# A change to a kernel

A Trainium2 kernel in raw Bass. Each change is traced through the code before it is run; then its result is given, and at the end why.

## The inputs

From the reference program:

~~~python
kernel_name = 'mk_adj_ffn_d1_adj_r2_12a894'
_drawn_inputs = setup_inputs
def setup_inputs(seed: int=0):
    np.random.seed(seed)
    _w = jnp.asarray
    def _rec_inputs():
        import jax
        import jax.numpy as jnp
        _gk = jax.random.key(seed)
        x = -0.0005207 + 1.001 * jax.random.normal(jax.random.fold_in(_gk, 1), (4096, 128), jnp.float32)
        _a = jax.random.bernoulli(jax.random.fold_in(_gk, 2), 0.00195312, (4096, 4096))
        _af = _a.astype(jnp.float32)
        adj = _af
        return (x, adj)
    x, adj = _rec_inputs()
    def _L0_gnn_setup():
        import jax, jax.numpy as jnp
        import numpy as np
        N, M, D = (4096, 4096, 128)
        GAMMA = 0.1
        NEG = -9000000000000000.0
        XAVIER_GAIN = 1.414
        key = jax.random.key(seed)
        k1, k2, k3, k4, k5 = jax.random.split(key, 5)
        input1 = jax.random.normal(k1, (N, D), dtype=jnp.float32)
        input2 = jax.random.normal(k2, (M, D), dtype=jnp.float32)
        adj = (jax.random.uniform(k3, (N, M)) < 0.004).astype(jnp.float32)
        std = XAVIER_GAIN * float(np.sqrt(2.0 / (D + 1)))
        a1 = jax.random.normal(k4, (D, 1), dtype=jnp.float32) * std
        a2 = jax.random.normal(k5, (D, 1), dtype=jnp.float32) * std
        return {'input1': input1, 'input2': input2, 'adj': adj, 'a1': a1, 'a2': a2}
    _L0_gnn_all = _L0_gnn_setup()
    _L0_gnn_in = {k: v for k, v in _L0_gnn_all.items() if k in ('input2', 'a1', 'a2')}
    del _L0_gnn_all
    def _L0_ffn_setup():
        import jax, jax.numpy as jnp
        import numpy as np
        IN_CH = 128
        OUT_CH = 128
        key = jax.random.key(seed)
        kx, kw, kb = jax.random.split(key, 3)
        x = jax.random.normal(kx, (8, 2048, IN_CH), dtype=jnp.float32)
        bound = 1.0 / np.sqrt(IN_CH)
        weight = jax.random.uniform(kw, (OUT_CH, IN_CH), dtype=jnp.float32, minval=-bound, maxval=bound)
        bias = jax.random.uniform(kb, (OUT_CH,), dtype=jnp.float32, minval=-bound, maxval=bound)
        return {'x': x, 'weight': weight, 'bias': bias}
    _L0_ffn_all = _L0_ffn_setup()
    _L0_ffn_in = {k: v for k, v in _L0_ffn_all.items() if k in ('weight', 'bias')}
    del _L0_ffn_all
    return {'x': x, 'adj': adj, 'L0_gnn_input2': _L0_gnn_in['input2'], 'L0_gnn_a1': _L0_gnn_in['a1'], 'L0_gnn_a2': _L0_gnn_in['a2'], 'L0_ffn_weight': _L0_ffn_in['weight'], 'L0_ffn_bias': _L0_ffn_in['bias']}
def setup_inputs(seed=0):
    import zlib
    import numpy as np
    out = dict(_drawn_inputs(seed))
    spreads = {}
    factors = {'L0_ffn_bias': 3.466}
    for name, (base, spread) in spreads.items():
        noise = np.random.default_rng([zlib.crc32(name.encode()), seed]).standard_normal(out[name].shape)
        drawn = base * np.exp(spread * noise) if base else spread * noise
        out[name] = jnp.asarray(drawn.astype(out[name].dtype))
    for name, factor in factors.items():
        out[name] = (out[name] * factor).astype(out[name].dtype)
    return out
~~~

## The kernel

This version passes the check below. Parts that the changes do not touch are left out, as marked.

~~~python
from contextlib import ExitStack
from math import log
import concourse.bass as bass
from concourse import mybir
ALU = mybir.AluOpType
ACT = mybir.ActivationFunctionType
AX = mybir.AxisListType
F32 = mybir.dt.float32
F16 = mybir.dt.float16
I32 = mybir.dt.int32
BF16 = mybir.dt.bfloat16
P = 128
N, M, D = 4096, 4096, 128
TILES = 2
CHUNK = TILES * P
CHUNKS = N // CHUNK
JT = M // P
QUARTERS = 4
# ... lines 19 to 26 left out
STEEP = -1e30
TINY = 1e-30
EPI = 7
# ... lines 30 to 39 left out
def gnn_ffn(nc, x, adj, in2, a_pair, w_t, bias, s1_rows, out):
    with ExitStack() as ctx:
        def sb(name, shape, dt):
            return ctx.enter_context(nc.sbuf_tensor(name, shape, dt))
        def ps(name, shape, dt):
            return ctx.enter_context(nc.psum_tensor(name, shape, dt))
        def sem(name):
            return ctx.enter_context(nc.semaphore(name))
# ... lines 48 to 62 left out
        late = sb("late", [P, 5, TILES * D], F32)
        xn = late[:, 0, :].rearrange("p (t d) -> p t d", d=D)
        xn_t = late[:, 1, :]
        x1_bias = late[:, 2, :].rearrange("p (t d) -> p t d", d=D)
        o_buf = [late[:, 3 + b, :] for b in range(2)]
        product_out = plus[0][:, :, :].rearrange("p a b -> p (a b)").bitcast(F32)
        a1_bc = sb("a1_bc", [P, D], F32)
        a2_bc = minus[0][:, 0, :].bitcast(F32)
        bias_bc = sb("bias_bc", [P, D], F32)
# ... lines 72 to 78 stand in the diff
        s2_max = sb("s2_max", [P, 1], F32)
        top = sb("top", [P, 1], F32)
# ... lines 81 to 103 left out
        deg = [[sb(f"deg{b}_{t}", [P, 1], F32) for t in range(TILES)] for b in range(AHEAD)]
        x1 = [sb(f"x1_{b}", [P, TILES, D], F32) for b in range(2)]
# ... lines 106 to 112 stand in the diff
        acc_y = [ps(f"acc_y{t}", [P, 512], F32) for t in range(TILES)]
        acc_u = [ps(f"acc_u{t}", [P, 512], F32) for t in range(TILES)]
        acc_v = [ps(f"acc_v{t}", [P, 512], F32) for t in range(TILES)]
# ... lines 116 to 118 left out
        xnt_ps = turned[:, 0:CHUNK]
        ffn_ps = small[:, 0:CHUNK]
        spread_ps = small[:, CHUNK:2 * CHUNK]
        a_row = late[0:1, 0, :]
        a_ps = turned[:, 0:2 * D]
        last_ps = [small[:, 0:P], acc_u[0][:, 0:P]]
# ... lines 125 to 129 left out
        gen_e = [halves[q // 2][:, q % 2, :] for q in range(QUARTERS)]
        halves_m = [as_f32(minus[0]), as_f32(minus[1])]
        gen_mask = [halves_m[q // 2][:, q % 2, :] for q in range(QUARTERS)]
        gen_in2 = weights[0][:, :].bitcast(F32).rearrange(
            "p (t d) -> p t d", d=WC)
        gen_max = weights[2][:, :].bitcast(F32)[:, 0:QUARTERS * CHUNK]
# ... lines 136 to 146 stand in the diff
        s1_stored = [sem(f"s1_stored{b}") for b in range(2)]
        s1_spread = sem("s1_spread")
# ... lines 149 to 155 stand in the diff
        range_ops = sem("range_ops")
        outside_summed = sem("outside_summed")
# ... lines 158 to 168 left out
        smax_turned = sem("smax_turned")
        top_ready = sem("top_ready")
# ... lines 171 to 193 left out
        epi_step = sem("epi_step")
# ... lines 195 to 197 left out
        tile_left = sem("tile_left")
# ... lines 199 to 205 stand in the diff
        x1b_ready = sem("x1b_ready")
        out_ready = sem("out_ready")
        def cols(tile):
            return slice(tile * P, (tile + 1) * P)
# ... lines 210 to 218 left out
        def inner(c):
            return c >= 1
# ... lines 221 to 234 left out
        def _(sp):
            def load_x(n, b):
                sp.wait_ge(pre_scaled, n - 1)
                sp.wait_ge(y_left, 2 * n - 2)
                sp.dma_start(x_in[b][:, :, :], x[n]).then_inc(x_landed[b], 16)
            def store_s1(n, b):
                if n < SPREAD:
                    sp.wait_ge(s1_ready, n + 1)
                    sp.dma_start(s1_rows[n:n + 1, :], s1_bc[b][0:1, :]).then_inc(s1_stored[b], 16)
                else:
                    sp.wait_ge(pre_pool, PRE * n + 3)
                    sp.dma_start(s1_rows[n].rearrange("(p t) -> p t", t=TILES), pre_s1[b][:, :]).then_inc(s1_stored[b], 16)
            def load_s1(n, b):
                sp.wait_ge(s1_stored[b], landed(n, b))
                sp.wait_ge(steep_done, 4 * n - 4)
                sp.dma_start(s1_bc[b][:, :], s1_rows[n].partition_broadcast(P)).then_inc(s1_landed[b], 16)
            sp.dma_start(a_row, a_pair.unsqueeze(0)).then_inc(a_landed, 16)
# ... lines 252 to 257 stand in the diff
            sp.wait_ge(adj_landed[2][0], 16)
            load_x(2, 0)
            store_s1(1, 1)
            for c in range(CHUNKS):
                b = c % 2
                if c + 2 < CHUNKS and c + 2 >= SPREAD:
                    store_s1(c + 2, b)
# ... lines 265 to 272 stand in the diff
                if c + 2 < CHUNKS:
# ... lines 274 to 277 left out
            sp.wait_ge(out_ready, CHUNKS - 1)
            sp.dma_start(out[CHUNKS - 2], o_buf[CHUNKS % 2]).then_inc(out_stored[CHUNKS % 2], 16)
            last = (CHUNKS - 1) % 2
            for t in range(TILES):
                sp.wait_ge(out_ready, CHUNKS + t)
                sp.dma_start(out[CHUNKS - 1][:, cols(t)], o_buf[last][:, cols(t)]).then_inc(out_stored[last], 16)
            def stores_done():
                for b in range(2):
                    sp.wait_ge(out_stored[b], 16 * CHUNKS // 2 + (16 if b == last else 0))
                for b in range(2):
                    sp.wait_ge(s1_stored[b], 16 * CHUNKS // 2)
            with sp.If(range_left(sp) != 0):
                stores_done()
                sp.dma_start(gen_in2[:, :, 0:D], in2.rearrange("p q j d -> p (q j) d")).then_inc(gen_weights, 16)
                with sp.Fori(0, CHUNKS) as n:
                    for q in range(QUARTERS):
                        sp.dma_start(stage[:, q, :], adj[n, q]).then_inc(gen_loaded, 16)
                    sp.dma_start(s1_bc[0][:, :], s1_rows[n].partition_broadcast(P)).then_inc(gen_loaded, 16)
                    sp.dma_start(x_in[0][:, :, :], x[n]).then_inc(gen_loaded, 16)
                    sp.wait_ge(gen_step, GEN * n + GEN)
                    sp.dma_start(out[n], o_buf[0]).then_inc(gen_stored, 16)
                    wait_apart(sp, gen_stored, 16 * n + 16)
            stores_done()
        @block.gpsimd
        def _(pool):
            nc.gpsimd.memset(ident[:, :], 0.0).then_inc(ident_zeroed, 1)
# ... lines 304 to 306 left out
            nc.gpsimd.affine_select(out=ident[:, :], in_=ident[:, :], compare_op=ALU.not_equal, fill=1.0,
                                    base=0, pattern=[[-1, P]], channel_multiplier=1).then_inc(consts_ready, 1)
# ... lines 309 to 313 left out
            def row_sums(n, b):
                wait_apart(pool, pre_moments, TILES * (n + 1))
                nc.gpsimd.tensor_scalar(pre_var[:, :], pre_mv[:, :, 1], EPS, None,
                                        ALU.add).then_inc(pre_pool, 1)
# ... lines 318 to 329 left out
            def factors(n, b, first):
# ... lines 331 to 333 left out
                nc.gpsimd.tensor_scalar(pre_h[:, :], pre_s1[b][:, :], g_col[:, 0:1], None,
                                        ALU.add).then_inc(pre_pool, 1)
# ... lines 336 to 339 left out
                                        ALU.mult, ALU.min).then_inc(pre_pool, 1)
# ... lines 341 to 356 stand in the diff
                    last_add = nc.gpsimd.tensor_tensor(x1_bias[:, t, :], x1[b][:, t, :], bias_bc[:, :], ALU.add)
                last_add.then_inc(x1b_ready, 1)
            def factor_columns():
# ... lines 360 to 368 left out
                nc.gpsimd.tensor_tensor(b_rest[:, :], b_lifted[:, :], w_u[:, :, 0, D],
                                        ALU.subtract).then_inc(lifted, 1)
                nc.gpsimd.tensor_tensor(w_v[:, :, 1, D], d_lifted[:, :], w_v[:, :, 0, D],
                                        ALU.subtract).then_inc(factor_cols, 1)
# ... lines 373 to 376 left out
            load_adj(0, (0,))
# ... lines 378 to 395 stand in the diff
                    post_bias(c - 1, 1 - b)
# ... lines 397 to 402 left out
            def last_rstd(n, t):
                wait_apart(pool, post_moments, TILES * n + t + 1)
# ... lines 405 to 411 stand in the diff
                nc.gpsimd.tensor_tensor(x1_bias[:, t, :], x1[b][:, t, :], bias_bc[:, :], ALU.add)\
                    .then_inc(x1b_ready, 1)
            last = CHUNKS - 1
            last_rstd(last, 0)
            pool.wait_ge(out_ready, last)
            last_bias(last, 0, last % 2)
            last_bias(last, 1, last % 2)
            last_rstd(last, 1)
            with pool.If(range_left(pool) != 0):
                with pool.Fori(0, CHUNKS) as n:
                    wait_apart(pool, gen_step, GEN * n + 23)
# ... lines 423 to 429 stand in the diff
            def sign_tests(n, q, b):
# ... lines 431 to 433 left out
                for k in range(QJ):
                    jt = q * QJ + k
                    ins = nc.scalar.activation(steep[:, h, k, :].rearrange("q (t p) -> q t p", t=TILES), s1_tiles[b],
                                               ACT.Relu,
                                               bias=steep_s2[:, jt:jt + 1], scale=STEEP)
                ins.then_inc(steep_done, 1)
            def exps(n, b):
                act.wait_ge(pre_pool, PRE * (n + 1))
                if n >= 2:
                    act.wait_ge(tile_left, 2 * n - 2)
# ... lines 444 to 449 left out
            def copy_spread(n, b):
# ... lines 451 to 455 left out
                nc.scalar.activation(s1_tiles[b], spread_ps.rearrange("q (t p) -> q t p", t=TILES), ACT.Copy).then_inc(s1_ready, 1)
            def copy_turned(n):
                act.wait_ge(xn_turned, n + 1)
                if inner(n):
                    act.wait_ge(ffn_done, n)
                nc.scalar.activation(xn_t, xnt_ps, ACT.Copy).then_inc(xnt_ready, 1)
            act.wait_ge(a_spread, 1)
            nc.scalar.activation(a1_bc[:, :], a_ps[:, 0:D], ACT.Copy).then_inc(a_ready, 1)
            nc.scalar.activation(a2_bc, a_ps[:, D:2 * D], ACT.Copy).then_inc(a_ready, 1)
            for q in range(QUARTERS):
                act.wait_ge(in2_landed[q], 16)
                nc.scalar.activation(w_y[:, q * QJ:(q + 1) * QJ, 0, 0:D], in2_f[:, q * QJ:(q + 1) * QJ, :],
                                     ACT.Copy, scale=WSCALE).then_inc(wy_high, 1)
            def high_u(q):
                act.wait_ge(u_val, q + 1)
                nc.scalar.activation(w_u[:, q * QJ:(q + 1) * QJ, 0, 0:D], val_u[q % 2], ACT.Copy,
                                     scale=1.0 / LOSCALE).then_inc(u_high, 1)
            def high_v(q):
                act.wait_ge(v_val, q + 1)
                nc.scalar.activation(w_v[:, q * QJ:(q + 1) * QJ, 0, 0:D], val_v[q % 2], ACT.Copy,
                                     scale=WSCALE).then_inc(v_high, 1)
            def value_v(q):
                if q >= 2:
                    act.wait_ge(v_low, q - 1)
                for k in range(QJ):
                    jt = q * QJ + k
                    ins = nc.scalar.activation(val_v[q % 2][:, k, :], in2_f[:, jt, :], ACT.Copy,
                                               scale=bd[:, 1, jt:jt + 1])
                ins.then_inc(v_val, 1)
            copy_spread(0, 0)
# ... lines 486 to 491 stand in the diff
            value_v(0)
# ... lines 493 to 538 left out
            for t in range(TILES):
                act.wait_ge(xn_turned, CHUNKS + t)
                if t == 0:
                    act.wait_ge(ffn_done, CHUNKS - 1)
                nc.scalar.activation(xn_t[:, cols(t)], xnt_ps[:, cols(t)], ACT.Copy).then_inc(xnt_ready, 1)
            with act.If(range_left(act) != 0):
                with act.Fori(0, CHUNKS) as n:
                    act.wait_ge(gen_step, GEN * n + 14)
                    for q in range(QUARTERS):
                        ins = nc.scalar.activation(gen_e[q], gen_e[q], ACT.Exp)
                    ins.then_inc(gen_step, 1)
# ... lines 550 to 560 stand in the diff
                if n >= 1:
                    pe.wait_ge(s1_ready, n)
                    pe.wait_ge(y_left, 2)
                if n >= 4:
                    pe.wait_ge(out_ready, n - 3)
                for t in range(TILES):
                    ins = nc.tensor.matmul(spread_ps[:, cols(t)], pre_s1[b][:, t:t + 1].to_broadcast([P, P]),
                                           ident[:, :], start=True, stop=True)
                ins.then_inc(s1_spread, 1)
            def linear(n):
                pe.wait_ge(xnt_ready, n + 1)
                pe.wait_ge(s1_ready, min(n + 4, SPREAD))
                if inner(n):
                    pe.wait_ge(out_ready, n)
                if n == RANGE_AT:
                    pe.wait_ge(range_step, 5)
# ... lines 577 to 583 stand in the diff
                for jt in range(q * QJ, (q + 1) * QJ):
                    ins = nc.tensor.matmul(acc[:, 0:width], left[:, jt, cols(t)],
# ... lines 586 to 588 left out
            def pair(acc, left, right, q, width=2 * WC):
                ends = [None] * TILES
                for k in range(QJ):
                    for t in range(TILES):
                        jt = q * QJ + (k + t * QJ // 2) % QJ
                        ends[t] = nc.tensor.matmul(acc[t][:, 0:width], left[:, jt, cols(t)],
                                                   right[:, jt, :, :].rearrange("p a b -> p (a b)")[:, 0:width],
                                                   start=(q == 0 and k == 0),
                                                   stop=(q == QUARTERS - 1 and k == QJ - 1))
# ... lines 598 to 624 left out
            def y_tile(n, t, q):
                if q == 0:
                    pe.wait_ge(y_left, 2 * n + t - 1)
                pe.wait_ge(adj_landed[n % BUFS][q], adj_in(n, n % BUFS))
                ins = quarter(acc_y[t], adj_b[n % BUFS], w_y, t, q, WC + D)
                if q == QUARTERS - 1:
                    ins.then_inc(y_done, 1)
# ... lines 632 to 642 left out
            def masked_quarter(n, q):
# ... lines 644 to 646 left out
                if n and q == 0:
                    for t in range(TILES):
                        pe.wait_ge(tile_left, t + 1)
# ... lines 650 to 658 left out
                ends = pair(acc_v, minus[n], w_v, q)
                if q == QUARTERS - 1:
                    for ins in ends:
                        ins.then_inc(tile_done, 1)
            def warm(count):
                for _ in range(count):
                    nc.tensor.matmul(acc_v[0][:, 0:P], ident[:, :], ones[:, :], start=True, stop=True)
            pe.wait_ge(consts_ready, 1)
# ... lines 667 to 670 left out
            warm(6)
            pe.wait_ge(wy_ready, 1)
# ... lines 673 to 678 stand in the diff
                pe.wait_ge(wy_ready, q + 1)
                y_quarter(0, q)
            y_quarter(1, 0)
            pe.wait_ge(g_ready, 1)
            pe.wait_ge(factor_cols, 2)
            masked_quarter(0, 0)
            y_quarter(1, 1)
            y_quarter(1, 2)
            y_quarter(1, 3)
# ... lines 688 to 695 left out
            for q in range(QUARTERS):
                y_quarter(3, q)
            spread(2, 0)
            def slot(c, f):
                b = f % 2
                if not inner(c):
                    return
                if not ahead(c, 1):
# ... lines 704 to 722 stand in the diff
                    both(0, b, c)
                    if y_chunk(c) is None:
                        turn(c - 1)
                    pe.wait_ge(tile_left, 2 * c)
# ... lines 727 to 729 left out
                    if y_chunk(c) is not None:
                        turn(c - 1)
                if y_chunk(c) == CHUNKS - 1:
                    for q in range(QUARTERS):
                        y_tile(CHUNKS - 1, 0, q)
# ... lines 735 to 761 stand in the diff
                with pe.Fori(0, CHUNKS) as n:
                    pe.wait_ge(gen_step, GEN * n + 8)
                    for t in range(TILES):
                        ins = nc.tensor.transpose(turned[:, cols(t)], gen_max[:, cols(t)], ident[:, :])
                    ins.then_inc(gen_step, 1)
                    pe.wait_ge(gen_step, GEN * n + 11)
                    nc.tensor.matmul(small[:, 0:CHUNK], ones[:, :], late[:, 0, :],
                                     start=True, stop=True).then_inc(gen_step, 1)
                    pe.wait_ge(gen_step, GEN * n + 15)
                    for acc, left in ((acc_u, gen_e), (acc_y, [stage[:, q, :] for q in range(QUARTERS)])):
# ... lines 772 to 787 left out
        def _(dve):
# ... lines 789 to 805 left out
            def masks(n, q, b, f):
# ... lines 807 to 812 left out
                nc.vector.tensor_tensor(minus[b][:, qs, :], adj_b[f][:, qs, :], plus[b][:, qs, :],
                                        ALU.subtract).then_inc(minus_ready, 1)
            def linear_part(n, t, b):
# ... lines 816 to 821 left out
                if n >= AHEAD:
                    dve.wait_ge(tile_left, g + 1 - 2 * AHEAD)
                nc.vector.scalar_tensor_tensor(out=lin2[n % AHEAD][t][:, :], in0=acc[:, WC:WC + D], scalar=y_scale,
                                               in1=x_in[b][:, t, :], op0=ALU.mult,
                                               op1=ALU.add).then_inc(lin_step, 1)
# ... lines 827 to 829 left out
                nc.vector.scalar_tensor_tensor(out=lin2[n % AHEAD][t][:, :], in0=acc[:, 0:D], scalar=y_scale,
                                               in1=lin2[n % AHEAD][t][:, :], op0=ALU.mult,
                                               op1=ALU.add).then_inc(y_left, 1)
            def epilogue(n, t, b):
                g = 2 * n + t
                def after(step):
                    dve.wait_ge(epi_step, EPI * g + step)
                dve.wait_ge(num_ready, g + 1)
                nc.vector.scalar_tensor_tensor(out=num2[t][:, :], in0=acc_u[t][:, WC:2 * WC],
                                               scalar=ac[b][:, 1, t:t + 1], in1=num[t][:, :],
                                               op0=ALU.mult, op1=ALU.add).then_inc(epi_step, 1)
                after(1)
                dve.wait_ge(tile_done, g + 1)
                nc.vector.scalar_tensor_tensor(out=num[t][:, :], in0=acc_v[t][:, 0:WC],
                                               scalar=ac[b][:, 2, t:t + 1], in1=num2[t][:, :],
                                               op0=ALU.mult, op1=ALU.add).then_inc(epi_step, 1)
                after(2)
                nc.vector.scalar_tensor_tensor(out=num2[t][:, :], in0=acc_v[t][:, WC:2 * WC],
                                               scalar=ac[b][:, 2, t:t + 1], in1=num[t][:, :],
                                               op0=ALU.mult, op1=ALU.add).then_inc(epi_step, 1)
                after(3)
                nc.vector.tensor_scalar(zc[t][:, 0:1], num2[t][:, D:WC], TINY, None, ALU.max).then_inc(epi_step, 1)
                after(4)
                nc.vector.reciprocal(zc[t][:, 1:2], zc[t][:, 0:1]).then_inc(epi_step, 1)
                after(5)
# ... lines 855 to 860 stand in the diff
                after(7)
                nc.vector.bn_stats(post_st[:, t, :], x1[b][:, t, :]).then_inc(tile_left, 1)
            def last_numerator(n, b):
                g = 2 * n + 1
                def after(step):
                    dve.wait_ge(epi_step, EPI * g + step)
                dve.wait_ge(num_ready, g + 1)
                nc.vector.scalar_tensor_tensor(out=num2[1][:, :], in0=acc_u[1][:, WC:2 * WC],
                                               scalar=ac[b][:, 1, 1:2], in1=num[1][:, :],
                                               op0=ALU.mult, op1=ALU.add).then_inc(epi_step, 1)
                after(1)
                dve.wait_ge(tile_done, g + 1)
                nc.vector.scalar_tensor_tensor(out=num[1][:, :], in0=acc_v[1][:, 0:WC],
                                               scalar=ac[b][:, 2, 1:2], in1=num2[1][:, :],
                                               op0=ALU.mult, op1=ALU.add).then_inc(epi_step, 1)
                after(2)
                nc.vector.scalar_tensor_tensor(out=num2[1][:, :], in0=acc_v[1][:, WC:2 * WC],
                                               scalar=ac[b][:, 2, 1:2], in1=num[1][:, :],
                                               op0=ALU.mult, op1=ALU.add).then_inc(epi_step, 1)
                after(3)
                nc.vector.tensor_scalar(zc[1][:, 0:1], num2[1][:, D:WC], TINY, None, ALU.max).then_inc(epi_step, 1)
                after(4)
                nc.vector.reciprocal(zc[1][:, 1:2], zc[1][:, 0:1]).then_inc(epi_step, 1)
                after(5)
                nc.vector.tensor_scalar(num[1][:, 0:D], num2[1][:, 0:D], zc[1][:, 1:2], GAMMA,
                                        ALU.mult, ALU.mult).then_inc(epi_step, 1)
            def last_sum(n, b):
# ... lines 888 to 891 left out
                nc.vector.scalar_tensor_tensor(out=lin[:, :], in0=acc_y[1][:, WC:WC + D], scalar=y_scale,
                                               in1=x_in[b][:, 1, :], op0=ALU.mult, op1=ALU.add).then_inc(lin_step, 1)
                nc.vector.tensor_copy(deg[n % AHEAD][1][:, :], acc_y[1][:, D:WC]).then_inc(lin_step, 1)
                dve.wait_ge(lin_step, 2 * g + 1)
                nc.vector.scalar_tensor_tensor(out=lin[:, :], in0=acc_y[1][:, 0:D], scalar=y_scale,
                                               in1=lin[:, :], op0=ALU.mult, op1=ALU.add).then_inc(y_left, 1)
                dve.wait_ge(epi_step, EPI * g + 6)
                dve.wait_ge(y_left, g + 1)
                dve.wait_ge(lin_step, 2 * g + 2)
                nc.vector.scalar_tensor_tensor(out=x1[b][:, 1, :], in0=num[1][:, 0:D],
                                               scalar=deg[n % AHEAD][1][:, 0:1],
                                               in1=lin[:, :], op0=ALU.mult, op1=ALU.add).then_inc(epi_step, 1)
                dve.wait_ge(epi_step, EPI * g + 7)
                nc.vector.bn_stats(post_st[:, 1, :], x1[b][:, 1, :]).then_inc(tile_left, 1)
            def post_start(n):
                if inner(n):
                    wait_apart(dve, post_pool, 2 * n)
# ... lines 909 to 923 stand in the diff
                if n >= 2:
                    dve.wait_ge(out_stored[b], 16 * (n // 2))
# ... lines 926 to 933 stand in the diff
                if q < QUARTERS - 1:
                    return
                nc.vector.tensor_scalar(range_col[:, 0:1], g_col[:, 0:1], S2_RANGE, None, ALU.subtract)
                nc.vector.tensor_reduce(range_col[:, 1:2], s2[:, :], AX.X, ALU.min).then_inc(range_ops, 1)
                dve.wait_ge(range_step, QUARTERS)
# ... lines 939 to 954 left out
            def low_y(q):
                qs = slice(q * QJ, (q + 1) * QJ)
                dve.wait_ge(wy_high, q + 1)
                nc.vector.scalar_tensor_tensor(out=w_y[:, qs, 1, 0:D], in0=in2_f[:, qs, :], scalar=WSCALE,
                                               in1=w_y[:, qs, 0, 0:D], op0=ALU.mult,
                                               op1=ALU.subtract).then_inc(wy_ready, 1)
# ... lines 961 to 982 left out
            def low_u(q):
# ... lines 984 to 986 left out
                nc.vector.scalar_tensor_tensor(out=w_u[:, qs, 1, 0:D], in0=w_u[:, qs, 0, 0:D], scalar=-LOSCALE,
                                               in1=val_u[q % 2], op0=ALU.mult, op1=ALU.add).then_inc(u_low, 1)
            def low_v(q):
# ... lines 990 to 992 left out
                nc.vector.scalar_tensor_tensor(out=w_v[:, qs, 1, 0:D], in0=val_v[q % 2], scalar=WSCALE,
                                               in1=w_v[:, qs, 0, 0:D], op0=ALU.mult,
                                               op1=ALU.subtract).then_inc(v_low, 1)
            dve.wait_ge(s2_ready, QUARTERS)
# ... lines 997 to 1004 left out
            nc.vector.tensor_scalar(bd_arg[:, 0, :], s2[:, :], g_col[:, 0:1], None,
                                    ALU.subtract).then_inc(bd_arg_ready, 1)
            nc.vector.tensor_scalar(bd_arg[:, 1, :], s2[:, :], g_col[:, 0:1], SLOPE,
                                    ALU.subtract, ALU.mult).then_inc(bd_arg_ready, 1)
# ... lines 1009 to 1032 left out
            def slot(c, f):
                b = f % 2
                if inner(c) and ahead(c, 2):
                    pre_start(c + 2, b)
                if inner(c) and y_chunk(c - 1) is not None:
                    for t in range(TILES if ahead(c, 2) else 1):
                        linear_part(y_chunk(c - 1), t, y_chunk(c - 1) % 2)
# ... lines 1040 to 1046 stand in the diff
                    for t in range(TILES):
                        linear_part(2, t, 0)
                    masks(1, 0, 1, 1)
                if not inner(c):
                    pre_start(2, 0)
                if c >= RANGE_FROM and c < RANGE_FROM + QUARTERS:
                    range_check(c - RANGE_FROM)
# ... lines 1054 to 1060 stand in the diff
                    last_moments(c, 1)
                    last_finish(c, 0, b)
# ... lines 1063 to 1074 left out
            def last_moments(n, t):
                if t == 0:
# ... lines 1077 to 1088 stand in the diff
                if t == 0:
# ... lines 1090 to 1096 stand in the diff
                dve.wait_ge(gen_weights, 16)
                nc.vector.memset(gen_in2[:, :, D:WC], 1.0).then_inc(gen_ones, 1)
                with dve.Fori(0, CHUNKS) as n:
                    quarters = range(QUARTERS)
# ... lines 1101 to 1103 left out
                    for jt in range(JT):
                        k = (jt % QJ) * CHUNK
                        ins = nc.vector.tensor_scalar(gen_e[jt // QJ][:, k:k + CHUNK].rearrange("q (t p) -> q t p", t=TILES),
                                                      s1_tiles[0],
                                                      s2[:, jt:jt + 1], None, ALU.add)
# ... lines 1109 to 1164 left out
                    for t in range(TILES):
                        ins = nc.vector.scalar_tensor_tensor(out=lin2[0][t][:, :], in0=acc_y[t][:, 0:D],
                                                             scalar=1.0 - GAMMA, in1=x_in[0][:, t, :],
                                                             op0=ALU.mult, op1=ALU.add)
                    ins.then_inc(gen_step, 1)
                    after(20)
                    for t in range(TILES):
                        ins = nc.vector.scalar_tensor_tensor(out=x1[0][:, t, :], in0=acc_u[t][:, 0:D],
                                                             scalar=zc[t][:, 2:3], in1=lin2[0][t][:, :],
                                                             op0=ALU.mult, op1=ALU.add)
                    ins.then_inc(gen_step, 1)
                    after(21)
                    for t in range(TILES):
                        ins = nc.vector.bn_stats(post_st[:, t, :], x1[0][:, t, :])
                    ins.then_inc(gen_step, 1)
                    wait_apart(dve, gen_step, GEN * n + 22)
                    for t in range(TILES):
                        ins = nc.vector.bn_aggr(post_mv[:, t, :], post_st[:, t, :])
                    ins.then_inc(gen_step, 1)
# ... lines 1184 to 1190 stand in the diff
                    after(29)
                    for t in range(TILES):
                        ins = nc.vector.tensor_tensor(x1_bias[:, t, :], x1[0][:, t, :], bias_bc[:, :], ALU.add)
                    ins.then_inc(gen_step, 1)
                    after(30)
                    nc.vector.tensor_tensor(o_buf[0], ffn_ps, late[:, 2, :],
                                            ALU.add).then_inc(gen_step, 1)
def kernel(x, adj, L0_gnn_input2, L0_gnn_a1, L0_gnn_a2, L0_ffn_weight, L0_ffn_bias):
# ... lines 1199 to 1201 left out
    adj_tiles = np.ascontiguousarray(
        np.asarray(adj).reshape(CHUNKS, P, TILES, P, QUARTERS, QJ).transpose(0, 4, 3, 5, 2, 1)
    ).reshape(CHUNKS, QUARTERS, P, QJ * CHUNK)
# ... lines 1205 to 1219 left out
~~~

## The check

Each version is built for the chip and then run in the instruction-level simulator with its race detector on. The run must end, and the outputs must be finite and agree with the reference within bounds. A version can fail by a data race, a semaphore race, a deadlock, NaN or inf, wrong values, a read of memory that it has not written, or a refusal by the build. The simulator fills memory that was never written with NaN and refuses most reads of bytes that still belong to an earlier tile. The race detector takes semaphore waits and drains, with what follows from them, as order. Queue order serves between TensorE's matmuls and transposes, except in the row-tile case below; on another engine it does not order a compute instruction's write after an earlier compute instruction's read, whatever the distance. It also counts as data races, when nothing orders them, two engines on one PSUM bank and 32-partition quadrant, reads included; two matmuls from different row tiles of one tiling mode into one bank and quadrant; and two Pool instructions in which different Q7 cores both read or both write the same 16 partitions, the cores being counted from each operand's start partition. A wait on an engine's compute instruction covers its earlier compute instructions. Most reads of SBUF or PSUM bytes last written under another tensor's name are refused, padding included.

## Change 1, to the kernel above

~~~diff
--- before.py
+++ after.py
@@ -72,7 +72,8 @@
         wt_sb = sb("wt_sb", [P, D], F32)
         ident = sb("ident", [P, P], F32)
         ones = sb("ones", [P, P], F32)
-        minus_ident = sb("minus_ident", [P, P], F32)
+        centre = sb("centre", [P, P], F32)
+        wt_centred = sb("wt_centred", [P, D], F32)
         neg_half = sb("neg_half", [P, TILES], F32)
         s2 = sb("s2", [P, JT], F32)
         steep_s2 = sb("steep_s2", [P, JT], F32)
@@ -106,7 +107,7 @@
         post_st = sb("post_st", [P, TILES, 6], F32)
         post_mv = sb("post_mv", [P, TILES, 2], F32)
         post_var = sb("post_var", [P, TILES], F32)
-        post_rstd = sb("post_rstd", [P, TILES], F32)
+        post_rstd = [sb(f"post_rstd{b}", [P, TILES], F32) for b in range(2)]
         in2_top = sb("in2_top", [P, QUARTERS], F32)
         range_col = sb("range_col", [P, 8], F32)
         outside = sb("outside", [1, 1], I32)
@@ -136,11 +137,13 @@
         gen_mcol = post_var
         g_ps = acc_v[1][:, 0:P]
         g_bc_ps = acc_v[1][:, P:P + 1]
+        centred_ps = acc_v[1][:, 2 * P:2 * P + D]
         in2_landed = [sem(f"in2_landed{q}") for q in range(QUARTERS)]
         a_landed = sem("a_landed")
         a_spread = sem("a_spread")
         a_ready = sem("a_ready")
         ffn_w_landed = sem("ffn_w_landed")
+        bias_landed = sem("bias_landed")
         adj_landed = [[sem(f"adj_landed{b}_{q}") for q in range(QUARTERS)] for b in range(BUFS)]
         x_landed = [sem(f"x_landed{b}") for b in range(2)]
         out_stored = [sem(f"out_stored{b}") for b in range(2)]
@@ -149,7 +152,9 @@
         s1_ready = sem("s1_ready")
         s1_landed = [sem(f"s1_landed{b}") for b in range(2)]
         consts_ready = sem("consts_ready")
-        ident_negated = sem("ident_negated")
+        centre_ready = sem("centre_ready")
+        wt_summed = sem("wt_summed")
+        wt_ready = sem("wt_ready")
         ident_zeroed = sem("ident_zeroed")
         waits_apart = sem("waits_apart")
         range_step = sem("range_step")
@@ -199,7 +204,6 @@
         post_stats = sem("post_stats")
         post_moments = sem("post_moments")
         post_pool = sem("post_pool")
-        xn_ready = sem("xn_ready")
         xn_turned = sem("xn_turned")
         xnt_ready = sem("xnt_ready")
         ffn_done = sem("ffn_done")
@@ -252,6 +256,7 @@
             sp.dma_start(x_in[0][:, :, :], x[0]).then_inc(x_landed[0], 16)
             for q in range(QUARTERS):
                 sp.dma_start(in2_f[:, q * QJ:(q + 1) * QJ, :], in2[:, q]).then_inc(in2_landed[q], 16)
+            sp.dma_start(wt_sb[:, :], w_t).then_inc(ffn_w_landed, 16)
             store_s1(0, 0)
             sp.wait_ge(adj_landed[1][1], 16)
             sp.dma_start(x_in[1][:, :, :], x[1]).then_inc(x_landed[1], 16)
@@ -265,8 +270,7 @@
                 if c + 3 < CHUNKS:
                     load_x(c + 3, 1 - b)
                 if c == 0:
-                    sp.dma_start(wt_sb[:, :], w_t).then_inc(ffn_w_landed, 16)
-                    sp.dma_start(bias_bc[:, :], bias.partition_broadcast(P)).then_inc(ffn_w_landed, 16)
+                    sp.dma_start(bias_bc[:, :], bias.partition_broadcast(P)).then_inc(bias_landed, 16)
                 if c >= 2:
                     sp.wait_ge(out_ready, c - 1)
                     sp.dma_start(out[c - 2], o_buf[b]).then_inc(out_stored[b], 16)
@@ -341,16 +345,18 @@
                 wait_apart(pool, pre_pool, PRE * n + 6)
                 nc.gpsimd.tensor_scalar(ac_arg[b][:, 1, :], ac_arg[b][:, 0, :], -log(LOSCALE), None,
                                         ALU.add).then_inc(pre_pool, 1)
-            def post_factor(n):
+            def post_factor(n, b):
+                if n >= 2:
+                    pool.wait_ge(out_ready, n - 1)
                 wait_apart(pool, post_moments, TILES * (n + 1))
                 nc.gpsimd.tensor_scalar(post_var[:, :], post_mv[:, :, 1], EPS, None,
                                         ALU.add).then_inc(post_pool, 1)
                 pool.wait_ge(post_pool, 2 * n + 1)
-                nc.gpsimd.tensor_tensor(post_rstd[:, :], post_var[:, :], neg_half[:, :],
+                nc.gpsimd.tensor_tensor(post_rstd[b][:, :], post_var[:, :], neg_half[:, :],
                                         ALU.pow).then_inc(post_pool, 1)
             def post_bias(n, b):
                 if not inner(n):
-                    pool.wait_ge(ffn_w_landed, 32)
+                    pool.wait_ge(bias_landed, 16)
                 else:
                     pool.wait_ge(out_ready, n)
                 for t in range(TILES):
@@ -378,18 +384,18 @@
             row_sums(0, 0)
             load_adj(0, (1, 2, 3))
             load_adj(1)
+            pool.wait_ge(consts_ready, 1)
+            nc.gpsimd.tensor_scalar(centre[:, :], ident[:, :], -1.0 / D, None, ALU.add).then_inc(centre_ready, 1)
             factor_columns()
             factors(0, 0, True)
             load_adj(2)
             load_adj(3)
-            nc.gpsimd.tensor_scalar(minus_ident[:, :], ident[:, :], -1.0, 1.0, ALU.mult, ALU.mult)\
-                .then_inc(ident_negated, 1)
             row_sums(1, 1)
             factors(1, 1, False)
             for c in range(CHUNKS):
                 b = c % 2
                 if c >= 1:
-                    post_factor(c - 1)
+                    post_factor(c - 1, 1 - b)
                 if c + 2 < CHUNKS:
                     row_sums(c + 2, b)
                 if c >= 1:
@@ -405,7 +411,7 @@
                 nc.gpsimd.tensor_scalar(post_var[:, t:t + 1], post_mv[:, t, 1:2], EPS, None,
                                         ALU.add).then_inc(post_pool, 1)
                 pool.wait_ge(post_pool, 2 * n + 2 * t + 1)
-                nc.gpsimd.tensor_tensor(post_rstd[:, t:t + 1], post_var[:, t:t + 1], neg_half[:, t:t + 1],
+                nc.gpsimd.tensor_tensor(post_rstd[n % 2][:, t:t + 1], post_var[:, t:t + 1], neg_half[:, t:t + 1],
                                         ALU.pow).then_inc(post_pool, 1)
             def last_bias(n, t, b):
                 wait_apart(pool, epi_step, EPI * (2 * n + t) + EPI)
@@ -423,7 +429,7 @@
                     nc.gpsimd.tensor_scalar(post_var[:, :], post_mv[:, :, 1], EPS, None,
                                             ALU.add).then_inc(gen_step, 1)
                     pool.wait_ge(gen_step, GEN * n + 24)
-                    nc.gpsimd.tensor_tensor(post_rstd[:, :], post_var[:, :], neg_half[:, :],
+                    nc.gpsimd.tensor_tensor(post_rstd[0][:, :], post_var[:, :], neg_half[:, :],
                                             ALU.pow).then_inc(gen_step, 1)
         @block.scalar
         def _(act):
@@ -486,6 +492,8 @@
             act.wait_ge(s2_signs, 1)
             act.wait_ge(s1_ready, 1)
             sign_tests(0, 0, 0)
+            act.wait_ge(wt_summed, 1)
+            nc.scalar.activation(wt_centred[:, :], centred_ps, ACT.Copy).then_inc(wt_ready, 1)
             act.wait_ge(bd_arg_ready, 2)
             nc.scalar.activation(bd[:, :, :], bd_arg[:, :, :], ACT.Exp).then_inc(bd_ready, 1)
             act.wait_ge(bd_ready, 1)
@@ -550,11 +558,11 @@
         @block.tensor
         def _(pe):
             def turn(n):
-                pe.wait_ge(xn_ready, n + 1)
+                pe.wait_ge(tile_left, 2 * n + 2)
                 if inner(n):
                     pe.wait_ge(xnt_ready, n)
                 for t in range(TILES):
-                    ins = nc.tensor.transpose(xnt_ps[:, cols(t)], xn[:, t, :], ident[:, :])
+                    ins = nc.tensor.transpose(xnt_ps[:, cols(t)], x1[n % 2][:, t, :], ident[:, :])
                 ins.then_inc(xn_turned, 1)
             def spread(n, b):
                 pe.wait_ge(pre_pool, PRE * n + 3)
@@ -577,7 +585,7 @@
                     nc.tensor.matmul(outside_ps, range_col[:, 6:7], ones[:, 0:1],
                                      start=True, stop=True).then_inc(outside_summed, 1)
                 for t in range(TILES):
-                    ins = nc.tensor.matmul(ffn_ps[:, cols(t)], xn_t[:, cols(t)], wt_sb[:, :],
+                    ins = nc.tensor.matmul(ffn_ps[:, cols(t)], xn_t[:, cols(t)], wt_centred[:, :],
                                            start=True, stop=True)
                 ins.then_inc(ffn_done, 1)
             def quarter(acc, left, right, t, q, width=2 * WC):
@@ -673,6 +681,9 @@
             y_quarter(0, 0)
             pe.wait_ge(smax_ready, 1)
             nc.tensor.transpose(g_ps[0:1, :], s2_max[:, :], ident[:, :]).then_inc(smax_turned, 1)
+            pe.wait_ge(centre_ready, 1)
+            pe.wait_ge(ffn_w_landed, 16)
+            nc.tensor.matmul(centred_ps, centre[:, :], wt_sb[:, :], start=True, stop=True).then_inc(wt_summed, 1)
             pe.wait_ge(top_ready, 1)
             nc.tensor.matmul(g_bc_ps, ones[0:1, :], top[0:1, :], start=True, stop=True).then_inc(top_spread, 1)
             for q in range(1, QUARTERS):
@@ -704,19 +715,16 @@
                     pe.wait_ge(tile_left, 2 * c - 1)
                     both(0, b, c)
                     pe.wait_ge(tile_left, 2 * c)
+                    turn(c - 1)
                     both(1, b, c)
-                    turn(c - 1)
-                    y_tile(c, 1, 0)
-                    y_tile(c, 1, 1)
                     linear(c - 1)
-                    y_tile(c, 1, 2)
-                    turn_tile()
-                    y_tile(c, 1, 3)
+                    for q in range(QUARTERS):
+                        y_tile(c, 1, q)
                     return
                 if c == 1:
                     for q in range(QUARTERS):
                         masked_quarter(1, q)
-                    pe.wait_ge(ffn_w_landed, 32)
+                    pe.wait_ge(wt_ready, 1)
                     turn(0)
                 else:
                     pe.wait_ge(tile_left, 2 * c - 1)
@@ -735,27 +743,22 @@
                 elif y_chunk(c) is not None:
                     y_pair(y_chunk(c), y_chunk(c) % BUFS)
                 linear(c - 1)
-            def turn_tile():
-                pe.wait_ge(xn_ready, CHUNKS)
-                pe.wait_ge(xnt_ready, CHUNKS - 1)
-                nc.tensor.transpose(xnt_ps[:, cols(0)], xn[:, 0, :], ident[:, :]).then_inc(xn_turned, 1)
-            def turn_centred():
-                last = CHUNKS - 1
-                pe.wait_ge(epi_step, EPI * 2 * CHUNKS)
-                nc.tensor.matmul(xnt_ps[:, cols(1)], x1[last % 2][:, 1, :], ident[:, :], start=True, stop=False)
-                pe.wait_ge(ident_negated, 1)
-                pe.wait_ge(post_moments, 2 * CHUNKS)
-                nc.tensor.matmul(xnt_ps[:, cols(1)], post_mv[:, 1, 0:1].to_broadcast([P, P]), minus_ident[:, :],
-                                 start=False, stop=True).then_inc(xn_turned, 1)
+            def turn_tile(t):
+                pe.wait_ge(epi_step, EPI * (2 * CHUNKS - 1 + t))
+                if t == 0:
+                    pe.wait_ge(xnt_ready, CHUNKS - 1)
+                nc.tensor.transpose(xnt_ps[:, cols(t)], x1[(CHUNKS - 1) % 2][:, t, :],
+                                    ident[:, :]).then_inc(xn_turned, 1)
             def linear_tile(t):
                 pe.wait_ge(xnt_ready, CHUNKS + t)
                 if t == 0:
                     pe.wait_ge(out_ready, CHUNKS - 1)
-                nc.tensor.matmul(last_ps[t], xn_t[:, cols(t)], wt_sb[:, :],
+                nc.tensor.matmul(last_ps[t], xn_t[:, cols(t)], wt_centred[:, :],
                                  start=True, stop=True).then_inc(ffn_done, 1)
             run_slots(slot)
+            turn_tile(0)
             linear_tile(0)
-            turn_centred()
+            turn_tile(1)
             linear_tile(1)
             with pe.If(range_left(pe) != 0):
                 pe.wait_ge(gen_ones, 1)
@@ -855,6 +858,8 @@
                 nc.vector.tensor_tensor(zc[t][:, 2:3], zc[t][:, 1:2], deg[n % AHEAD][t][:, :], ALU.mult).then_inc(epi_step, 1)
                 after(6)
                 dve.wait_ge(y_left, g + 1)
+                if n >= 2:
+                    dve.wait_ge(xn_turned, n - 1)
                 nc.vector.scalar_tensor_tensor(out=x1[b][:, t, :], in0=num2[t][:, 0:D], scalar=zc[t][:, 2:3],
                                                in1=lin2[n % AHEAD][t][:, :], op0=ALU.mult, op1=ALU.add)\
                     .then_inc(epi_step, 1)
@@ -909,15 +914,6 @@
                 wait_apart(dve, tile_left, 2 * n + 2)
                 for t in range(TILES):
                     nc.vector.bn_aggr(post_mv[:, t, :], post_st[:, t, :]).then_inc(post_moments, 1)
-            def post_end(n, b):
-                dve.wait_ge(post_pool, 2 * n + 2)
-                dve.wait_ge(post_moments, 2 * n + 2)
-                if inner(n):
-                    dve.wait_ge(xn_turned, n)
-                for t in range(TILES):
-                    ins = nc.vector.tensor_scalar(xn[:, t, :], x1[b][:, t, :], post_mv[:, t, 0:1],
-                                                  post_rstd[:, t:t + 1], ALU.subtract, ALU.mult)
-                ins.then_inc(xn_ready, 1)
             def finish(n, b):
                 dve.wait_ge(ffn_done, n + 1)
                 dve.wait_ge(x1b_ready, n + 1)
@@ -926,8 +922,12 @@
                 if n == RANGE_AT:
                     dve.wait_ge(outside_summed, 1)
                     nc.vector.tensor_copy(outside[:, :], outside_ps).then_inc(outside_ready, 1)
-                nc.vector.tensor_tensor(o_buf[b], ffn_ps, late[:, 2, :],
-                                        ALU.add).then_inc(out_ready, 1)
+                dve.wait_ge(post_pool, 2 * n + 2)
+                for t in range(TILES):
+                    ins = nc.vector.scalar_tensor_tensor(out=o_buf[b][:, cols(t)], in0=ffn_ps[:, cols(t)],
+                                                         scalar=post_rstd[b][:, t:t + 1], in1=x1_bias[:, t, :],
+                                                         op0=ALU.mult, op1=ALU.add)
+                ins.then_inc(out_ready, 1)
             def range_check(q):
                 nc.vector.tensor_reduce(in2_top[:, q:q + 1], w_y[:, q * QJ:(q + 1) * QJ, 0, 0:D], AX.XY, ALU.max,
                                         apply_absolute_value=True).then_inc(range_step, 1)
@@ -1040,7 +1040,6 @@
                 if inner(c):
                     if c >= 2:
                         finish(c - 2, b)
-                    post_end(c - 1, 1 - b)
                 if not inner(c):
                     dve.wait_ge(u_low, QUARTERS)
                     dve.wait_ge(v_low, QUARTERS)
@@ -1054,7 +1053,6 @@
                 if not ahead(c, 1):
                     epilogue(c, 0, b)
                     last_moments(c, 0)
-                    last_centre(c, 0, b)
                     last_numerator(c, b)
                     finish(c - 1, 1 - b)
                     last_sum(c, b)
@@ -1077,12 +1075,6 @@
                     wait_apart(dve, post_pool, 2 * n)
                 wait_apart(dve, tile_left, 2 * n + t + 1)
                 nc.vector.bn_aggr(post_mv[:, t, :], post_st[:, t, :]).then_inc(post_moments, 1)
-            def last_centre(n, t, b):
-                dve.wait_ge(post_moments, 2 * n + t + 1)
-                if t == 0:
-                    dve.wait_ge(xn_turned, n)
-                nc.vector.tensor_scalar(xn[:, t, :], x1[b][:, t, :], post_mv[:, t, 0:1], None,
-                                        ALU.subtract).then_inc(xn_ready, 1)
             def last_finish(n, t, b):
                 dve.wait_ge(ffn_done, n + t + 1)
                 dve.wait_ge(x1b_ready, n + t + 1)
@@ -1090,7 +1082,7 @@
                     dve.wait_ge(out_stored[b], 16 * (n // 2))
                 dve.wait_ge(post_pool, 2 * n + 2 * t + 2)
                 nc.vector.scalar_tensor_tensor(out=o_buf[b][:, cols(t)], in0=last_ps[t],
-                                               scalar=post_rstd[:, t:t + 1], in1=x1_bias[:, t, :],
+                                               scalar=post_rstd[b][:, t:t + 1], in1=x1_bias[:, t, :],
                                                op0=ALU.mult, op1=ALU.add).then_inc(out_ready, 1)
             run_slots(slot)
             with dve.If(range_left(dve) != 0):
@@ -1184,7 +1176,7 @@
                     after(25)
                     for t in range(TILES):
                         ins = nc.vector.tensor_scalar(xn[:, t, :], x1[0][:, t, :], post_mv[:, t, 0:1],
-                                                      post_rstd[:, t:t + 1], ALU.subtract, ALU.mult)
+                                                      post_rstd[0][:, t:t + 1], ALU.subtract, ALU.mult)
                     ins.then_inc(gen_step, 1)
                     after(27)
                     nc.vector.tensor_copy(xn_t, xnt_ps).then_inc(gen_step, 1)
~~~

### Trace

1. Hunks in order.
 - SBUF: `minus_ident` becomes `centre`; `wt_centred` is new; `post_rstd` becomes two buffers.
 - PSUM: `centred_ps = acc_v[1][:, 2 * P:2 * P + D]` is new.
 - Semaphores: `bias_landed`, `centre_ready`, `wt_summed` and `wt_ready` are added; `ident_negated` and `xn_ready` are removed.
 - SP: the `wt_sb` load moves before `store_s1(0, 0)`; bias signals `bias_landed`.
 - Pool: `post_factor(n, b)` waits `out_ready`; `post_bias` waits `bias_landed`; `centre` is computed after `load_adj(1)`; `minus_ident` is dropped; `last_rstd` and the general path index `post_rstd`.
 - ACT: copies `centred_ps` to `wt_centred` after `sign_tests(0, 0, 0)`.
 - PE: `turn` transposes `x1`; `linear` uses `wt_centred`; one start-up matmul is added between the `g_ps` transpose and the `g_bc_ps` matmul; the last slot is reordered; `turn_tile(t)` replaces `turn_centred`.
 - DVE: `post_end` and `last_centre` go; `finish` scales by rstd; `epilogue` waits `xn_turned`.

2. Algebra. `centre` is ident plus -1/128, that is I - J/128, which is symmetric. The matmul gives `centre.T @ wt_sb`, the weight with its column means removed. Then x1 @ wt_centred equals (x1 - mean) @ W, and `finish` multiplies by the per-row rstd and adds `x1_bias`. This matches the old normalise-then-multiply up to rounding.

3. First access to each new name. `centre` is written by Pool after `consts_ready`, and PE waits `centre_ready`. `wt_sb` is covered by `pe.wait_ge(ffn_w_landed, 16)`, with one DMA now on that semaphore. `wt_centred` is written by ACT, and slot 1 waits `wt_ready` before `turn(0)` and `linear(0)`. `bias_bc` is covered by `bias_landed` 16. The bytes are in order.

4. Can start-up deadlock? PE before the new matmul needs `wy_ready` 1, `smax_ready`, `centre_ready` and the weight DMA. Pool reaches `centre` after `row_sums(0, 0)`, which needs chunk 0's moments. ACT reaches its `wt_summed` wait after `copy_spread(0, 0)` and the sign tests. No printed wait leads from these back to ACT's new copy, so no cycle appears.

5. Who else uses the bank `acc_v[1]` at that moment? All three slices lie in the one 512-fp32 tensor, 2 KiB, hence one bank: `g_ps` at columns 0-127, `g_bc_ps` at 128, `centred_ps` at 256-383. The Trainium skill's PSUM page says two engines must be kept apart per bank and quadrant, not per address; disjoint columns still collide.

6. PE's sequence is now: transpose into `g_ps[0:1, :]` with `smax_turned`; wait `centre_ready` and `ffn_w_landed`; matmul into `centred_ps`; wait `top_ready`; matmul into `g_bc_ps`. Between `smax_turned` and `top_ready`, some engine must read `g_ps` out of PSUM to fill `top`. That reading line is left out, but Pool and DMA cannot read PSUM, so it is DVE or ACT. Formerly PE touched the bank again only after `top_ready`. Now it writes all 128 partitions, quadrant 0 among them, with `top_ready` not yet waited for. Question: does either new wait imply that the read is done?

7. `ffn_w_landed` comes from an SP DMA queued after the x and in2 loads, with no printed wait on `top_ready`. `centre_ready` comes from Pool, whose earlier work is identity building, `row_sums(0, 0)` and the adj loads. The printed link is `pre_moments`, if DVE raised it after reading `g_ps`. But ACT's `copy_spread(0, 0)` stands before the exps that feed `factor_cols`, and PE waits `factor_cols` before `masked_quarter(0, 0)`. So `spread(0, 0)` must stand earlier on PE. The printed run from `y_quarter(0, 0)` through `y_quarter(1, 0)` does not hold it, so it precedes the `g_ps` transpose. It waits `pre_pool` 3, which needs `pre_moments`. Hence chunk 0's moments come before the transpose and cannot imply that its result was read. The centred matmul and the read of `g_ps` are unordered.

8. The ACT side of the same bank. ACT waits `wt_summed`, then reads `centred_ps`. PE waits `top_ready`, then writes `g_bc_ps`. No wait of PE covers ACT's copy before that write: `wt_ready` is first waited for in slot 1. ACT's earlier waits, `s2_signs` and `s1_ready`, belong to the sign tests, whose printed operands do not use g. The increment of `s2_signs` is left out, so an order from that side is not shown. The later read of `g_bc_ps` into `g_col` meets ACT's copy in the same way. The first masked matmul into this bank is safe, because `factor_cols` follows ACT's `bd` exps, which follow the copy.

9. Steady state, `x1` reuse. At n = 2, `dve.wait_ge(xn_turned, 1)` requires `turn(0)`, done in slot 1. At n = 9 it is 8, from `turn(7)`. At n = 15 it is 14, from `turn(13)` in slot 14. Pool's reads of the old `x1` are covered by `finish(c - 2)`, which waits `x1b_ready` earlier in the slot.

10. `post_rstd` reuse. `post_factor(2, 0)` waits `out_ready` 1, when chunk 0 is finished. `last_rstd(15, 0)` has no such wait, but it waits `post_moments` 31, raised by DVE in slot 15 after `finish(13)`; that closes buffer 1. Buffer 0 belongs to chunk 14.

11. Tail. `turn_tile(0)` waits `epi_step` 7 * 31 = 217, which is tile 30 with its `x1` written. `turn_tile(1)` waits 224, after tile 31. Between them `linear_tile(0)` waits `xnt_ready` 16, so ACT's read of the `turned` bank is over before its second half is written. `finish` takes one PSUM tensor, one SBUF tensor and a pointer scalar, a legal form.

12. Weighing. Arithmetic, counts and steady-state reuse hold. The fault is in start-up: the matmul into `centred_ps` writes a bank while another engine may be reading `g_ps` in quadrant 0, with no wait between them; the ACT copy against the `g_bc_ps` matmul is a second suspect. Missing order is what the detector reports, whatever the actual timing, so the forecast is a data race on the bank of `acc_v[1]`.

Verdict before the run: it fails with a data race (chance of passing: 7 in 100).

### Result

The version failed with a data race.

~~~text
PsumBankConflict: PSUM bank conflict (core 0): DVE READ(acc_v1) and the earlier PE WRITE(acc_v1) both use PSUM bank 5, partitions 0-31, and nothing orders them: the earlier instruction is PE instruction #39 and engine DVE is only synchronized with PE instructions through #38.
Prior Instruction I-1841 :  PE Matmult wait:S[ffn_w_landed]>=16 out=[dt.float32@acc_v1_set+256:[[512, 128], [1, 128]]] in=[dt.float32@wt_sb_set:[[128, 128], [1, 128]], dt.float32@centre_set:[[128, 128], [1, 128]]] start_tensor_calc=True stop_tensor_calc=True tile_size=(128, 128) tile_position=(0, 0)  update:S[wt_summed]++1
Current Instruction I-5656 : DVE TensorReduce wait:S[smax_turned]>=1 out=[dt.float32@top_set:[[1, 1], [1, 1]]] in=[dt.float32@acc_v1_set:[[512, 1], [1, 128]]] op=AluOpType.max axis=AxisListType.X  update:S[top_ready]++1
~~~

## Trying a fix

Step 6 found this fault. PE instruction #39 is the `centred_ps` matmul waiting `ffn_w_landed` 16; DVE's TensorReduce waits only `smax_turned` 1, through #38, and shares bank 5. Moving `centred_ps` to `acc_u[1]` also removes step 8's overlaps with `g_bc_ps`.

~~~diff
--- before.py
+++ after.py
@@ -138,5 +138,5 @@
         g_ps = acc_v[1][:, 0:P]
         g_bc_ps = acc_v[1][:, P:P + 1]
-        centred_ps = acc_v[1][:, 2 * P:2 * P + D]
+        centred_ps = acc_u[1][:, 0:D]
         in2_landed = [sem(f"in2_landed{q}") for q in range(QUARTERS)]
         a_landed = sem("a_landed")
~~~

The start-up matmul no longer shares a bank with `g_ps` or `g_bc_ps`. The printed first use of `acc_u` is `masked_quarter(0, 0)`, after `factor_cols` 2, which likely follows ACT's `bd` exps and so its earlier copy of `centred_ps`. No wait or allocation is added, so counts and space stay the same. The remaining risk is a left-out start-up use of `acc_u[1]`, or a later race that this one hid; both look small. Chance of passing: 88 in 100.

The patched version passed the check.

The passing run confirms that moving `centred_ps` to `acc_u[1]` clears the reported race; the patched version was not run on a chip. It cures the fault by separating the banks, adds no wait and keeps all of the change. The order of ACT's copy before the first masked write to `acc_u[1]` rests on left-out lines, as the try's "likely" says. Waiting for `top_ready` before the matmul would also order the reported pair, but would not by itself order step 8's.

## Why change 1 failed

The deciding rule is on the Trainium skill's PSUM page: engines are kept apart by bank and quadrant, not by address. Before the change, `pe.wait_ge(top_ready, 1)` stood between the transpose into `g_ps` and PE's next write of that bank, so the read was over by then.

On a chip the two may overlap. The PSUM page gives status 1004 and mostly wrong data for colliding reads, so `top` could come out wrong.

The trace in hindsight. The forecast was right, and by the true cause. Step 6 decided it: "Now it writes all 128 partitions, quadrant 0 among them, with `top_ready` not yet waited for".

The reading line was left out; step 6 inferred DVE or ACT, and the message names DVE. Step 7 inferred the place of `spread(0, 0)` from left-out code; the message settles that neither new wait ordered the read.

Step 8's second suspect, ACT's copy of `centred_ps` against the `g_bc_ps` matmul and the later read into `g_col`, was not reported, as the run stopped earlier. The patched version does not have it, since the copy now reads `acc_u[1]`. Whether left-out lines order that pair in the failing version stays open.

To carry over. When a change parks a new matmul output in spare columns of a PSUM bank already in use, list every other engine's read or write of that bank and quadrant. Check that waits order each one before or after the new write, since disjoint columns give no protection.
